# A change to a kernel

A Trainium2 kernel in raw Bass. Each change is traced through the code before it is run; then its result is given, and at the end why.

## The inputs

From the reference program:

~~~python
kernel_name = 'mk_rec_standalone_d1_rec_r8_d3ff70'
_drawn_inputs = setup_inputs
def setup_inputs(seed: int=0):
    np.random.seed(seed)
    _w = jnp.asarray
    def _rec_inputs():
        import jax
        import jax.numpy as jnp
        _rk = jax.random.key(seed)
        r_sae_features = jax.random.uniform(jax.random.fold_in(_rk, 1), (1024, 2048), jnp.float32, 0.0, 1)
        return r_sae_features
    r_sae_features = _rec_inputs()
    def _L0_rec_setup():
        import jax, jax.numpy as jnp
        import numpy as np
        B, N, D, O = (1024, 2048, 512, 512)
        key = jax.random.key(seed)
        ks = jax.random.split(key, 8)
        s = lambda k, shape, scale: jax.random.normal(k, shape, dtype=jnp.float32) * scale
        return {'sae_features': jax.random.uniform(ks[0], (B, N), dtype=jnp.float32), 'emb': s(ks[1], (N, D), 0.02), 'linear_w': s(ks[2], (O, N), 0.01), 'linear_b': s(ks[3], (O,), 0.01), 'mlp1_w': s(ks[4], (D, D), 0.04), 'mlp1_b': s(ks[5], (D,), 0.01), 'mlp2_w': s(ks[6], (O, D), 0.04), 'mlp2_b': s(ks[7], (O,), 0.01)}
    _L0_rec_all = _L0_rec_setup()
    _L0_rec_in = {k: v for k, v in _L0_rec_all.items() if k in ('emb', 'linear_w', 'linear_b', 'mlp1_w', 'mlp1_b', 'mlp2_w', 'mlp2_b')}
    del _L0_rec_all
    return {'r_sae_features': r_sae_features, 'L0_rec_emb': _L0_rec_in['emb'], 'L0_rec_linear_w': _L0_rec_in['linear_w'], 'L0_rec_linear_b': _L0_rec_in['linear_b'], 'L0_rec_mlp1_w': _L0_rec_in['mlp1_w'], 'L0_rec_mlp1_b': _L0_rec_in['mlp1_b'], 'L0_rec_mlp2_w': _L0_rec_in['mlp2_w'], 'L0_rec_mlp2_b': _L0_rec_in['mlp2_b']}
def setup_inputs(seed=0):
    import zlib
    import numpy as np
    out = dict(_drawn_inputs(seed))
    spreads = {}
    factors = {}
    for name, (base, spread) in spreads.items():
        noise = np.random.default_rng([zlib.crc32(name.encode()), seed]).standard_normal(out[name].shape)
        drawn = base * np.exp(spread * noise) if base else spread * noise
        out[name] = jnp.asarray(drawn.astype(out[name].dtype))
    for name, factor in factors.items():
        out[name] = (out[name] * factor).astype(out[name].dtype)
    return out
~~~

## The kernel

This version passes the check below.

~~~python
from contextlib import ExitStack
import concourse.bass as bass
from concourse import mybir
F32 = mybir.dt.float32
F32R = mybir.dt.float32r
ALU = mybir.AluOpType
ACT = mybir.ActivationFunctionType
P = 128
PA, PB, PC, PE_, PD, PF, PG = range(7)
STEPS = 4
SL_STEPS = 7 * STEPS
A12, A21, A11, A22 = range(4)
X_HALVES = {A12: (1, 0), A21: (0, 1), A11: (0, 0), A22: (1, 1)}
W_BLOCKS = {PB: [(1, 0)], PC: [(0, 1), (0, 0)], PD: [(1, 1)], PA: [(0, 0)], PE_: [(1, 1)],
            PF: [(1, 1), (0, 1)], PG: [(1, 0)]}
BANK_SET = {PA: 0, PB: 1, PC: 1, PE_: 0, PD: 1, PF: 0, PG: 0}
FRESH = (PA, PB, PC)
C_AT = {PB: 0, PA: 0, PD: 2, PE_: 2, PC: 6, PF: 6, PG: 4}
RING = 3
def build(nc, xT, emb, linT, w1T, w2T, bias, outT):
    KT, _, B = xT.shape
    D = emb.shape[2]
    DT = D // P
    NB = 512
    H = B // NB
    BANKS = DT * H
    NH = D // 2
    assert BANKS == 8 and H == 2 and KT == 16 and DT == 4
    RESULTS = [(j, 0, NB) for j in range(BANKS - 1)] + [(BANKS - 1, 0, NB // 2), (BANKS - 1, NB // 2, NB)]
    WARM_UPS = 7
    KB = 1024
    with ExitStack() as ctx:
        def sem(name):
            return ctx.enter_context(nc.semaphore(name))
        RING_AT, X_AT, SIG_AT, WRAW_AT, TAU_AT, S_AT, LIN_AT = 0, 48, 112, 128, 152, 168, 184
        base = (nc.sbuf_base + 31) // 32 * 32
        ctx.enter_context(nc.sbuf_tensor("arena", [P, 200 * 256], F32))
        b_sb = ctx.enter_context(nc.sbuf_tensor("b_sb", [P, 3, DT], F32))
        zeros = ctx.enter_context(nc.sbuf_tensor("zeros", [P, NB], mybir.dt.bfloat16))
        def at(name, shape, kb, dt=F32):
            return nc.alloc_sbuf_tensor_at(name, shape, dt, offset=base + kb * KB)
        mov_hi = at("mov_hi", [P, RING * 2, NB], RING_AT, F32R)
        mov_lo = at("mov_lo", [P, RING * 2, NB], RING_AT + 12, F32R)
        sta_hi = at("sta_hi", [P, RING * 2, NB], RING_AT + 24, F32R)
        sta_lo = at("sta_lo", [P, RING * 2, NB], RING_AT + 36, F32R)
        x = at("x", [P, 32, NB], X_AT)
        sig = at("sig", [P, 8, NB], SIG_AT)
        w_raw = at("w_raw", [P, RING * 4, NB], WRAW_AT)
        tau = at("tau", [P, 8, NB], TAU_AT)
        s = at("s", [P, BANKS, NB], S_AT)
        lin = at("lin", [P, BANKS, NB], LIN_AT)
        w1_hi = at("w1_hi", [P, DT, D], X_AT + 32, F32R)
        w1_lo = at("w1_lo", [P, DT, D], X_AT + 40, F32R)
        w2_hi = at("w2_hi", [P, DT, D], X_AT + 48, F32R)
        w2_lo = at("w2_lo", [P, DT, D], X_AT + 56, F32R)
        u_hi = at("u_hi", [P, BANKS, NB], TAU_AT, F32R)
        u_lo = at("u_lo", [P, BANKS, NB], X_AT, F32R)
        h_hi = at("h_hi", [P, BANKS, NB], RING_AT, F32R)
        h_lo = at("h_lo", [P, BANKS, NB], RING_AT + 16, F32R)
        psum = ctx.enter_context(nc.psum_tensor("psum", [P, BANKS, NB], F32))
        x0_loaded = [sem(f"x0_loaded{t}") for t in range(2)]
        e0_loaded = sem("e0_loaded")
        l0_loaded = sem("l0_loaded")
        w0_loaded = sem("w0_loaded")
        x0_hi_ready = sem("x0_hi_ready")
        w0_hi_ready = sem("w0_hi_ready")
        x0_lo_ready = sem("x0_lo_ready")
        w0_lo_ready = sem("w0_lo_ready")
        zeros_ready = sem("zeros_ready")
        x_loaded = [[sem(f"x_loaded{q}{j}") for j in range(STEPS)] for q in range(4)]
        w_loaded = [sem(f"w_loaded{i}") for i in range(RING)]
        xq_loaded = [sem(f"xq_loaded{i}") for i in range(4)]
        eq_loaded = [sem(f"eq_loaded{i}") for i in range(4)]
        w1_loaded = sem("w1_loaded")
        w2_loaded = sem("w2_loaded")
        b_loaded = sem("b_loaded")
        x_hi_ready = sem("x_hi_ready")
        w_hi_ready = sem("w_hi_ready")
        x_lo_ready = sem("x_lo_ready")
        w_lo_ready = sem("w_lo_ready")
        step_done = sem("step_done")
        x_combined = sem("x_combined")
        w_combined = sem("w_combined")
        x_sq_ready = sem("x_sq_ready")
        e_sq_ready = sem("e_sq_ready")
        bank_summed = sem("bank_summed")
        act_evicted = sem("act_evicted")
        dve_evicted = sem("dve_evicted")
        s_squared = sem("s_squared")
        q_summed = sem("q_summed")
        u_ready = sem("u_ready")
        u_hi_ready = sem("u_hi_ready")
        u_lo_ready = sem("u_lo_ready")
        mlp1_summed = sem("mlp1_summed")
        hid_ready = sem("hid_ready")
        hid_hi_ready = sem("hid_hi_ready")
        hid_lo_ready = sem("hid_lo_ready")
        mlp2_summed = sem("mlp2_summed")
        y_ready = sem("y_ready")
        w1_hi_ready = sem("w1_hi_ready")
        w1_lo_ready = sem("w1_lo_ready")
        w2_hi_ready = sem("w2_hi_ready")
        w2_lo_ready = sem("w2_lo_ready")
        stored = sem("stored")
        def slot(n):
            return n % RING * 2
        def w_landed(n):
            return sum(32 * len(W_BLOCKS[m // STEPS]) for m in range(1, n + 1) if m % RING == n % RING)
        def x_part(q, j):
            return x[:, q * 8 + 2 * j:q * 8 + 2 * j + 2, :]
        def sig_part(j):
            return sig[:, 2 * j:2 * j + 2, :]
        def tau_part(j):
            return tau[:, 2 * j:2 * j + 2, :]
        def w_part(n, op):
            at_ = n % RING * 4 + op * 2
            return w_raw[:, at_:at_ + 2, :]
        def x_source(n):
            i, j = divmod(n, STEPS)
            if i in (PC, PE_):
                return sig_part(j)
            return x_part({PA: A11, PB: A12, PD: A12, PF: A11, PG: A22}[i], j)
        def w_source(n):
            i, j = divmod(n, STEPS)
            return tau_part(j) if i in (PC, PE_) else w_part(n, 0)
        def x_combinings(n):
            return sum(m // STEPS in (PC, PE_, PD, PF) for m in range(n + 1))
        def w_combinings(n):
            return sum(m // STEPS in (PC, PE_, PF, PG) for m in range(n + 1))
        def xq_raw(k):
            return x[:, k % 4 * 2:k % 4 * 2 + 2, :]
        def xq_sq(k):
            return x[:, 8 + k % 4 * 2:8 + k % 4 * 2 + 2, :]
        def eq_raw(k):
            return sig[:, k % 4, :]
        def eq_sq(k):
            return sig[:, 4 + k % 4, :]
        def acts(i):
            return sum(4 for p in (PA, PC, PE_, PG) if p <= i)
        def dves(i):
            return sum(4 for p in (PB, PD, PF) if p <= i)
        block = ctx.enter_context(nc.Block())
        @block.sync
        def _(sp):
            def load_x(q, j):
                kh, bh = X_HALVES[q]
                k = kh * 8 + 2 * j
                sp.dma_start(x_part(q, j), xT[k:k + 2, :, bh * NB:(bh + 1) * NB].rearrange("a p n -> p a n")
                             ).then_inc(x_loaded[q][j], 16)
            def load_w(n):
                if n >= RING + 1:
                    sp.wait_ge(w_lo_ready, n - RING)
                elif n == RING:
                    sp.wait_ge(w0_lo_ready, 2)
                i, j = divmod(n, STEPS)
                for op, (kh, nh) in enumerate(W_BLOCKS[i]):
                    k = kh * 8 + 2 * j
                    for src, c0 in ((emb, 0), (linT, NH)):
                        sp.dma_start(w_part(n, op)[:, :, c0:c0 + NH],
                                     src[k:k + 2, :, nh * NH:(nh + 1) * NH].rearrange("a p n -> p a n")
                                     ).then_inc(w_loaded[n % RING], 16)
            for t in range(2):
                sp.dma_start(x[:, A11 * 8 + t, :], xT[t, :, 0:NB]).then_inc(x0_loaded[t], 16)
            for n in range(1, SL_STEPS):
                i, j = divmod(n, STEPS)
                if i == PA:
                    load_x(A11, j)
                if i == PB:
                    load_x(A12, j)
                load_w(n)
                if n == 1:
                    sp.dma_start(b_sb[:], bias).then_inc(b_loaded, 16)
                if 2 <= n < 2 + 2 * STEPS:
                    load_x((A21, A22)[n % 2], (n - 2) // 2)
            def load_q(k):
                if k == 0:
                    sp.wait_ge(x_lo_ready, PD * STEPS + STEPS - 1)
                if k >= 4:
                    sp.wait_ge(x_hi_ready, SL_STEPS + k - 4)
                sp.dma_start(xq_raw(k), xT[k, :, :].rearrange("p (a n) -> p a n", a=2)).then_inc(xq_loaded[k % 4], 16)
                if k >= 4:
                    sp.wait_ge(w_hi_ready, SL_STEPS + k - 4)
                sp.dma_start(eq_raw(k), emb[k, :, :]).then_inc(eq_loaded[k % 4], 16)
            for k in range(4):
                load_q(k)
            sp.wait_ge(w_lo_ready, SL_STEPS - 1)
            sp.dma_start(w_raw[:, 0:DT, :], w1T.rearrange("t p n -> p t n")).then_inc(w1_loaded, 16)
            sp.dma_start(w_raw[:, DT:2 * DT, :], w2T.rearrange("t p n -> p t n")).then_inc(w2_loaded, 16)
            for k in range(4, KT):
                load_q(k)
            for n, (j, c0, c1) in enumerate(RESULTS):
                h, o = divmod(j, DT)
                sp.wait_ge(y_ready, n + 1)
                sp.dma_start(outT[o, :, h * NB + c0:h * NB + c1], lin[:, j, c0:c1]).then_inc(stored, 16)
            sp.wait_ge(stored, 16 * len(RESULTS))
        @block.tensor
        def _(pe):
            def product(bank, sta, st, d, mov, mt, start=False, stop=False, skip=False):
                return nc.tensor.matmul(psum[:, bank, :], sta[:, st, d * P:(d + 1) * P], mov[:, mt, :],
                                        start=start, stop=stop, skip_group_check=skip)
            def three(bank, st, d, mt, start=False, stop=False, skip=False):
                product(bank, sta_hi, st, d, mov_hi, mt, start, skip=skip)
                product(bank, sta_hi, st, d, mov_lo, mt, skip=skip)
                return product(bank, sta_lo, st, d, mov_hi, mt, False, stop, skip=skip)
            pe.wait_ge(zeros_ready, 1)
            for _ in range(WARM_UPS):
                nc.tensor.matmul(psum[:, BANKS - 1, :], zeros[:, 0:P], zeros[:], start=True, stop=True)
            for t in range(2):
                pe.wait_ge(x0_hi_ready, t + 1)
                for d in range(DT):
                    pe.wait_ge(w0_hi_ready, 3 if t else 1 + d // 2)
                    product(d, sta_hi, t, d, mov_hi, t, start=t == 0)
                pe.wait_ge(w0_lo_ready, t + 1)
                for d in range(DT):
                    product(d, sta_lo, t, d, mov_hi, t)
                pe.wait_ge(x0_lo_ready, t + 1)
                for d in range(DT):
                    mm = product(d, sta_hi, t, d, mov_lo, t)
            mm.then_inc(step_done, 1)
            for n in range(1, SL_STEPS):
                i, j = divmod(n, STEPS)
                pe.wait_ge(w_hi_ready, n)
                pe.wait_ge(x_hi_ready, n)
                pe.wait_ge(x_lo_ready, n)
                pe.wait_ge(w_lo_ready, n)
                for d in range(DT):
                    if j == 0 and i in (PE_, PD, PF):
                        pe.wait_ge(act_evicted, acts({PE_: PA, PD: PC, PF: PE_}[i]) - DT + d + 1)
                    if j == 0 and i in (PC, PG):
                        pe.wait_ge(dve_evicted, dves(PB if i == PC else PF) - DT + d + 1)
                    for t in range(2):
                        mm = three(BANK_SET[i] * DT + d, slot(n) + t, d, slot(n) + t,
                                   start=i in FRESH and j == 0 and t == 0,
                                   stop=j == STEPS - 1 and t == 1,
                                   skip=i in (PE_, PD, PF, PG))
                    if d == DT - 1:
                        mm.then_inc(step_done, 1)
                    elif j == STEPS - 1:
                        mm.then_inc(bank_summed, 1)
            def use_for_bank(h, d, k):
                n = SL_STEPS + k
                return three(h * DT + d, slot(n), d, slot(n) + h, start=k == 0, stop=k == KT - 1)
            def wait_q(k):
                pe.wait_ge(w_hi_ready, SL_STEPS + k)
                pe.wait_ge(x_hi_ready, SL_STEPS + k)
                pe.wait_ge(x_lo_ready, SL_STEPS + k)
                pe.wait_ge(w_lo_ready, SL_STEPS + k)
            for k in range(KT - 2):
                wait_q(k)
                for h in (1, 0):
                    for d in range(DT):
                        if k == 0:
                            if h == 1:
                                pe.wait_ge(dve_evicted, dves(PD) - DT + d + 1)
                            else:
                                pe.wait_ge(act_evicted, acts(PG) - DT + d + 1)
                        mm = use_for_bank(h, d, k)
                mm.then_inc(step_done, 1)
            for k in (KT - 2, KT - 1):
                wait_q(k)
                for d in range(DT):
                    mm = use_for_bank(0, d, k)
                    if k == KT - 1:
                        mm.then_inc(q_summed, 1)
            for d in range(DT):
                use_for_bank(1, d, KT - 2)
                use_for_bank(1, d, KT - 1).then_inc(q_summed, 1)
            def mlp_bank(o, w_hi, w_lo, m_hi, m_lo, at_, bank, c0, c1):
                for d in range(DT):
                    for p, (w, m) in enumerate(((w_hi, m_hi), (w_hi, m_lo), (w_lo, m_hi))):
                        mm = nc.tensor.matmul(psum[:, bank, c0:c1], w[:, d, o * P:(o + 1) * P], m[:, at_ + d, c0:c1],
                                              start=d == 0 and p == 0, stop=d == DT - 1 and p == 2)
                return mm
            pe.wait_ge(w1_hi_ready, 1)
            pe.wait_ge(w1_lo_ready, 1)
            for h in range(H):
                pe.wait_ge(u_hi_ready, (h + 1) * DT)
                pe.wait_ge(u_lo_ready, (h + 1) * DT)
                for o in range(DT):
                    mlp_bank(o, w1_hi, w1_lo, u_hi, u_lo, h * DT, h * DT + o, 0, NB).then_inc(mlp1_summed, 1)
            pe.wait_ge(w2_hi_ready, 1)
            pe.wait_ge(w2_lo_ready, 1)
            for j, c0, c1 in RESULTS:
                h, o = divmod(j, DT)
                if (o, c0) == (0, 0):
                    pe.wait_ge(hid_hi_ready, (h + 1) * DT)
                    pe.wait_ge(hid_lo_ready, (h + 1) * DT)
                bank = j
                if c0 > 0:
                    bank = 0
                    pe.wait_ge(y_ready, 1)
                mlp_bank(o, w2_hi, w2_lo, h_hi, h_lo, h * DT, bank, c0, c1).then_inc(mlp2_summed, 1)
        @block.scalar
        def _(eng):
            def leading(n):
                i, j = divmod(n, STEPS)
                if n == RING:
                    eng.wait_ge(step_done, 1)
                elif n > RING:
                    eng.wait_ge(step_done, n - RING + 1)
                if i in (PC, PE_, PF, PG):
                    eng.wait_ge(w_combined, w_combinings(n))
                else:
                    eng.wait_ge(w_loaded[n % RING], w_landed(n))
                nc.scalar.copy(sta_hi[:, slot(n):slot(n) + 2, :], w_source(n)).then_inc(w_hi_ready, 1)
                if i in (PC, PE_, PD, PF):
                    eng.wait_ge(x_combined, x_combinings(n))
                else:
                    eng.wait_ge(x_loaded[{PA: A11, PB: A12, PG: A22}[i]][j], 16)
                nc.scalar.copy(mov_hi[:, slot(n):slot(n) + 2, :], x_source(n)).then_inc(x_hi_ready, 1)
            def evict(i):
                if i == PA:
                    eng.wait_ge(b_loaded, 16)
                for d in range(DT):
                    if d < DT - 1:
                        eng.wait_ge(bank_summed, i * (DT - 1) + d + 1)
                    else:
                        eng.wait_ge(step_done, (i + 1) * STEPS)
                    bank = psum[:, BANK_SET[i] * DT + d, :]
                    j = C_AT[i] + d % 2
                    if d < 2 and i == PG:
                        nc.scalar.activation(s[:, j, :], bank, ACT.Square).then_inc(act_evicted, 1)
                    elif d < 2:
                        nc.scalar.copy(s[:, j, :], bank).then_inc(act_evicted, 1)
                    else:
                        nc.scalar.activation(lin[:, j, :], bank, ACT.Identity, bias=b_sb[:, 0, j % DT:j % DT + 1]
                                             ).then_inc(act_evicted, 1)
            def square_sum(i):
                eng.wait_ge(dve_evicted, dves(i) - 2)
                j = C_AT[i]
                nc.scalar.activation(s[:, j:j + 2, :], s[:, j:j + 2, :], ACT.Square).then_inc(s_squared, 1)
            def squares(k):
                n = SL_STEPS + k
                eng.wait_ge(xq_loaded[k % 4], 16 * (k // 4 + 1))
                if k >= 4:
                    eng.wait_ge(x_lo_ready, n - 4)
                nc.scalar.activation(xq_sq(k), xq_raw(k), ACT.Square).then_inc(x_sq_ready, 1)
                eng.wait_ge(step_done, n - RING + 1)
                nc.scalar.activation(mov_hi[:, slot(n):slot(n) + 2, :], xq_raw(k), ACT.Square).then_inc(x_hi_ready, 1)
                eng.wait_ge(eq_loaded[k % 4], 16 * (k // 4 + 1))
                if k >= 4:
                    eng.wait_ge(w_lo_ready, n - 4)
                nc.scalar.activation(eq_sq(k), eq_raw(k), ACT.Square).then_inc(e_sq_ready, 1)
                nc.scalar.activation(sta_hi[:, slot(n), :], eq_raw(k), ACT.Square).then_inc(w_hi_ready, 1)
            eng.dma_start(w_raw[:, 0, 0:NH], emb[0, :, 0:NH]).then_inc(e0_loaded, 16)
            eng.dma_start(w_raw[:, 0, NH:], linT[0, :, 0:NH]).then_inc(l0_loaded, 16)
            eng.dma_start(w_raw[:, 1, 0:NH], emb[1, :, 0:NH]).then_inc(w0_loaded, 16)
            eng.dma_start(w_raw[:, 1, NH:], linT[1, :, 0:NH]).then_inc(w0_loaded, 16)
            eng.wait_ge(e0_loaded, 16)
            nc.scalar.copy(sta_hi[:, 0, 0:NH], w_raw[:, 0, 0:NH]).then_inc(w0_hi_ready, 1)
            eng.wait_ge(l0_loaded, 16)
            nc.scalar.copy(sta_hi[:, 0, NH:], w_raw[:, 0, NH:]).then_inc(w0_hi_ready, 1)
            eng.wait_ge(w0_loaded, 32)
            nc.scalar.copy(sta_hi[:, 1, :], w_raw[:, 1, :]).then_inc(w0_hi_ready, 1)
            for n in range(1, SL_STEPS + KT):
                if n < SL_STEPS:
                    leading(n)
                else:
                    squares(n - SL_STEPS)
                i, j = divmod(n - 2, STEPS)
                if j == STEPS - 1 and i in (PA, PC, PE_, PG):
                    evict(i)
                i, j = divmod(n - 3, STEPS)
                if j == STEPS - 1 and i in (PB, PD, PF):
                    square_sum(i)
                if n == SL_STEPS + 6:
                    eng.wait_ge(x_lo_ready, SL_STEPS - 1)
                    eng.wait_ge(w1_loaded, 16)
                    nc.scalar.copy(w1_hi[:], w_raw[:, 0:DT, :]).then_inc(w1_hi_ready, 1)
                if n == SL_STEPS + 9:
                    eng.wait_ge(w2_loaded, 16)
                    nc.scalar.copy(w2_hi[:], w_raw[:, DT:2 * DT, :]).then_inc(w2_hi_ready, 1)
            for j in range(BANKS):
                eng.wait_ge(u_ready, j + 1)
                nc.scalar.copy(u_hi[:, j, :], s[:, j, :]).then_inc(u_hi_ready, 1)
            for j in range(BANKS):
                o = j % DT
                eng.wait_ge(mlp1_summed, j + 1)
                nc.scalar.activation(s[:, j, :], psum[:, j, :], ACT.Relu, bias=b_sb[:, 1, o:o + 1], scale=0.5
                                     ).then_inc(hid_ready, 1)
                nc.scalar.activation(h_hi[:, j, :], psum[:, j, :], ACT.Relu, bias=b_sb[:, 1, o:o + 1], scale=0.5
                                     ).then_inc(hid_hi_ready, 1)
        @block.vector
        def _(dve):
            def combine_x(n):
                i, j = divmod(n, STEPS)
                if i == PC:
                    dve.wait_ge(x_loaded[A21][j], 16)
                    dve.wait_ge(x_loaded[A22][j], 16)
                    nc.vector.tensor_tensor(sig_part(j), x_part(A21, j), x_part(A22, j), ALU.add
                                            ).then_inc(x_combined, 1)
                if i == PE_:
                    if j > 0:
                        dve.wait_ge(x_loaded[A11][j], 16)
                    nc.vector.tensor_tensor(sig_part(j), sig_part(j), x_part(A11, j), ALU.subtract
                                            ).then_inc(x_combined, 1)
                if i == PD:
                    nc.vector.tensor_tensor(x_part(A12, j), x_part(A12, j), sig_part(j), ALU.subtract
                                            ).then_inc(x_combined, 1)
                if i == PF:
                    nc.vector.tensor_tensor(x_part(A11, j), x_part(A11, j), x_part(A21, j), ALU.subtract
                                            ).then_inc(x_combined, 1)
            def combine_w(n):
                i, j = divmod(n, STEPS)
                if i not in (PC, PE_, PF, PG):
                    return
                dve.wait_ge(w_loaded[n % RING], w_landed(n))
                if i == PC:
                    out, a, b = tau_part(j), w_part(n, 0), w_part(n, 1)
                elif i == PE_:
                    out, a, b = tau_part(j), w_part(n, 0), tau_part(j)
                elif i == PF:
                    out, a, b = w_part(n, 0), w_part(n, 0), w_part(n, 1)
                else:
                    out, a, b = w_part(n, 0), w_part(n, 0), tau_part(j)
                nc.vector.tensor_tensor(out, a, b, ALU.subtract).then_inc(w_combined, 1)
            def rest(n, w_src, x_src, w_tiles=2):
                dve.wait_ge(w_hi_ready, n)
                hi = sta_hi[:, slot(n):slot(n) + w_tiles, :].bitcast(F32)
                nc.vector.tensor_tensor(sta_lo[:, slot(n):slot(n) + w_tiles, :], w_src, hi, ALU.subtract
                                        ).then_inc(w_lo_ready, 1)
                dve.wait_ge(x_hi_ready, n)
                nc.vector.tensor_tensor(mov_lo[:, slot(n):slot(n) + 2, :], x_src,
                                        mov_hi[:, slot(n):slot(n) + 2, :].bitcast(F32), ALU.subtract
                                        ).then_inc(x_lo_ready, 1)
            def evict(i):
                for d in range(DT):
                    if d < DT - 1:
                        dve.wait_ge(bank_summed, i * (DT - 1) + d + 1)
                    else:
                        dve.wait_ge(step_done, (i + 1) * STEPS)
                    j = C_AT[i] + d % 2
                    dve.wait_ge(act_evicted, acts({PB: PA, PD: PE_, PF: PC}[i]))
                    to = (s if d < 2 else lin)[:, j, :]
                    nc.vector.tensor_tensor(to, to, psum[:, BANK_SET[i] * DT + d, :], ALU.add
                                            ).then_inc(dve_evicted, 1)
            nc.vector.memset(zeros[:], 0.0).then_inc(zeros_ready, 1)
            for t in range(2):
                dve.wait_ge(x0_loaded[t], 16)
                nc.vector.tensor_copy(mov_hi[:, t, :], x[:, A11 * 8 + t, :]).then_inc(x0_hi_ready, 1)
                dve.wait_ge(w0_hi_ready, 2 + t)
                nc.vector.tensor_tensor(sta_lo[:, t, :], w_raw[:, t, :], sta_hi[:, t, :].bitcast(F32), ALU.subtract
                                        ).then_inc(w0_lo_ready, 1)
                dve.wait_ge(x0_hi_ready, t + 1)
                nc.vector.tensor_tensor(mov_lo[:, t, :], x[:, A11 * 8 + t, :], mov_hi[:, t, :].bitcast(F32),
                                        ALU.subtract).then_inc(x0_lo_ready, 1)
            for n in range(1, SL_STEPS + KT):
                if n + 1 < SL_STEPS:
                    combine_w(n + 1)
                    combine_x(n + 1)
                if n < SL_STEPS:
                    rest(n, w_source(n), x_source(n))
                else:
                    k = n - SL_STEPS
                    dve.wait_ge(e_sq_ready, k + 1)
                    dve.wait_ge(x_sq_ready, k + 1)
                    dve.wait_ge(w_hi_ready, n)
                    nc.vector.tensor_tensor(sta_lo[:, slot(n), :], eq_sq(k), sta_hi[:, slot(n), :].bitcast(F32),
                                            ALU.subtract).then_inc(w_lo_ready, 1)
                    dve.wait_ge(x_hi_ready, n)
                    nc.vector.tensor_tensor(mov_lo[:, slot(n):slot(n) + 2, :], xq_sq(k),
                                            mov_hi[:, slot(n):slot(n) + 2, :].bitcast(F32), ALU.subtract
                                            ).then_inc(x_lo_ready, 1)
                i, j = divmod(n - 2, STEPS)
                if j == STEPS - 1 and i in (PB, PD, PF):
                    evict(i)
                if n == SL_STEPS + 6:
                    dve.wait_ge(w1_hi_ready, 1)
                    nc.vector.tensor_tensor(w1_lo[:], w_raw[:, 0:DT, :], w1_hi[:].bitcast(F32), ALU.subtract
                                            ).then_inc(w1_lo_ready, 1)
                if n == SL_STEPS + 9:
                    dve.wait_ge(w2_hi_ready, 1)
                    nc.vector.tensor_tensor(w2_lo[:], w_raw[:, DT:2 * DT, :], w2_hi[:].bitcast(F32), ALU.subtract
                                            ).then_inc(w2_lo_ready, 1)
            dve.wait_ge(s_squared, 3)
            dve.wait_ge(act_evicted, acts(PG))
            for h in range(H):
                for d in range(DT):
                    j = h * DT + d
                    dve.wait_ge(q_summed, j + 1)
                    nc.vector.tensor_tensor(s[:, j, :], s[:, j, :], psum[:, j, :], ALU.subtract
                                            ).then_inc(u_ready, 1)
                for d in range(DT):
                    j = h * DT + d
                    dve.wait_ge(u_hi_ready, j + 1)
                    nc.vector.tensor_tensor(u_lo[:, j, :], s[:, j, :], u_hi[:, j, :].bitcast(F32), ALU.subtract
                                            ).then_inc(u_lo_ready, 1)
            for j in range(BANKS):
                dve.wait_ge(hid_ready, j + 1)
                dve.wait_ge(hid_hi_ready, j + 1)
                nc.vector.tensor_tensor(h_lo[:, j, :], s[:, j, :], h_hi[:, j, :].bitcast(F32), ALU.subtract
                                        ).then_inc(hid_lo_ready, 1)
            for n, (j, c0, c1) in enumerate(RESULTS):
                o, bank = j % DT, j if c0 == 0 else 0
                dve.wait_ge(mlp2_summed, n + 1)
                nc.vector.scalar_tensor_tensor(out=lin[:, j, c0:c1], in0=psum[:, bank, c0:c1],
                                               scalar=b_sb[:, 2, o:o + 1], in1=lin[:, j, c0:c1],
                                               op0=ALU.add, op1=ALU.add).then_inc(y_ready, 1)
def kernel(r_sae_features, L0_rec_emb, L0_rec_linear_w, L0_rec_linear_b, L0_rec_mlp1_w, L0_rec_mlp1_b,
           L0_rec_mlp2_w, L0_rec_mlp2_b):
    import numpy as np
    import concourse.bacc as bacc
    from concourse.bass_utils import run_bass_kernel_spmd
    def tiled(a):
        a = np.ascontiguousarray(a)
        return a.reshape(a.shape[0] // P, P, a.shape[1])
    x = np.asarray(r_sae_features)
    biases = np.stack([np.asarray(b) for b in (L0_rec_linear_b, L0_rec_mlp1_b, L0_rec_mlp2_b)])
    O = biases.shape[1]
    arrays = {
        "xT": tiled(x.T),
        "emb": tiled(np.asarray(L0_rec_emb)),
        "linT": tiled(np.asarray(L0_rec_linear_w).T),
        "w1T": tiled(np.asarray(L0_rec_mlp1_w).T),
        "w2T": tiled(np.asarray(L0_rec_mlp2_w).T),
        "bias": np.ascontiguousarray(biases.reshape(3, O // P, P).transpose(2, 0, 1)),
    }
    nc = bacc.Bacc("TRN2", target_bir_lowering=False, num_devices=1)
    ins = [nc.dram_tensor(n, a.shape, mybir.dt.from_np(a.dtype), kind="ExternalInput").ap() for n, a in arrays.items()]
    outT = nc.dram_tensor("outT", (O // P, P, x.shape[0]), F32, kind="ExternalOutput").ap()
    build(nc, *ins, outT)
    r = run_bass_kernel_spmd(nc, [arrays], core_ids=[0])
    return np.ascontiguousarray(r.results[0]["outT"].reshape(O, x.shape[0]).T)
~~~

## The check

Each version is built for the chip and then run in the instruction-level simulator with its race detector on. The run must end, and the outputs must be finite and agree with the reference within bounds. A version can fail by a data race, a semaphore race, a deadlock, NaN or inf, wrong values, a read of memory that it has not written, or a refusal by the build. The simulator fills memory that was never written with NaN and refuses most reads of bytes that still belong to an earlier tile. The race detector takes semaphore waits and drains, with what follows from them, as order. Queue order serves between TensorE's matmuls and transposes, except in the row-tile case below; on another engine it does not order a compute instruction's write after an earlier compute instruction's read, whatever the distance. It also counts as data races, when nothing orders them, two engines on one PSUM bank and 32-partition quadrant, reads included; two matmuls from different row tiles of one tiling mode into one bank and quadrant; and two Pool instructions in which different Q7 cores both read or both write the same 16 partitions, the cores being counted from each operand's start partition. A wait on an engine's compute instruction covers its earlier compute instructions. Most reads of SBUF or PSUM bytes last written under another tensor's name are refused, padding included.

## Change 1, to the kernel above

~~~diff
--- before.py
+++ after.py
@@ -159,8 +159,9 @@
                         sp.dma_start(w_part(n, op)[:, :, c0:c0 + NH],
                                      src[k:k + 2, :, nh * NH:(nh + 1) * NH].rearrange("a p n -> p a n")
                                      ).then_inc(w_loaded[n % RING], 16)
-            for t in range(2):
-                sp.dma_start(x[:, A11 * 8 + t, :], xT[t, :, 0:NB]).then_inc(x0_loaded[t], 16)
+            sp.dma_start(x[:, A11 * 8, :], xT[0, :, 0:NB]).then_inc(x0_loaded[0], 16)
+            sp.dma_start(w_raw[:, 0, NH:], linT[0, :, 0:NH]).then_inc(l0_loaded, 16)
+            sp.dma_start(w_raw[:, 1, 0:NH], emb[1, :, 0:NH]).then_inc(w0_loaded, 16)
             for n in range(1, SL_STEPS):
                 i, j = divmod(n, STEPS)
                 if i == PA:
@@ -217,7 +218,21 @@
                 for d in range(DT):
                     mm = product(d, sta_hi, t, d, mov_lo, t)
             mm.then_inc(step_done, 1)
-            for n in range(1, SL_STEPS):
+            pe.wait_ge(w_hi_ready, 1)
+            pe.wait_ge(x_hi_ready, 1)
+            for d in range(DT):
+                for t in range(2):
+                    product(d, sta_hi, slot(1) + t, d, mov_hi, slot(1) + t)
+            pe.wait_ge(w_lo_ready, 1)
+            for d in range(DT):
+                for t in range(2):
+                    product(d, sta_lo, slot(1) + t, d, mov_hi, slot(1) + t)
+            pe.wait_ge(x_lo_ready, 1)
+            for d in range(DT):
+                for t in range(2):
+                    mm = product(d, sta_hi, slot(1) + t, d, mov_lo, slot(1) + t)
+            mm.then_inc(step_done, 1)
+            for n in range(2, SL_STEPS):
                 i, j = divmod(n, STEPS)
                 pe.wait_ge(w_hi_ready, n)
                 pe.wait_ge(x_hi_ready, n)
@@ -303,6 +318,8 @@
                 else:
                     eng.wait_ge(w_loaded[n % RING], w_landed(n))
                 nc.scalar.copy(sta_hi[:, slot(n):slot(n) + 2, :], w_source(n)).then_inc(w_hi_ready, 1)
+                if n == 1:
+                    return
                 if i in (PC, PE_, PD, PF):
                     eng.wait_ge(x_combined, x_combinings(n))
                 else:
@@ -343,8 +360,7 @@
                 nc.scalar.activation(eq_sq(k), eq_raw(k), ACT.Square).then_inc(e_sq_ready, 1)
                 nc.scalar.activation(sta_hi[:, slot(n), :], eq_raw(k), ACT.Square).then_inc(w_hi_ready, 1)
             eng.dma_start(w_raw[:, 0, 0:NH], emb[0, :, 0:NH]).then_inc(e0_loaded, 16)
-            eng.dma_start(w_raw[:, 0, NH:], linT[0, :, 0:NH]).then_inc(l0_loaded, 16)
-            eng.dma_start(w_raw[:, 1, 0:NH], emb[1, :, 0:NH]).then_inc(w0_loaded, 16)
+            eng.dma_start(x[:, A11 * 8 + 1, :], xT[1, :, 0:NB]).then_inc(x0_loaded[1], 16)
             eng.dma_start(w_raw[:, 1, NH:], linT[1, :, 0:NH]).then_inc(w0_loaded, 16)
             eng.wait_ge(e0_loaded, 16)
             nc.scalar.copy(sta_hi[:, 0, 0:NH], w_raw[:, 0, 0:NH]).then_inc(w0_hi_ready, 1)
@@ -414,26 +430,26 @@
                 else:
                     out, a, b = w_part(n, 0), w_part(n, 0), tau_part(j)
                 nc.vector.tensor_tensor(out, a, b, ALU.subtract).then_inc(w_combined, 1)
-            def rest(n, w_src, x_src, w_tiles=2):
+            def rest_w(n, source):
                 dve.wait_ge(w_hi_ready, n)
-                hi = sta_hi[:, slot(n):slot(n) + w_tiles, :].bitcast(F32)
-                nc.vector.tensor_tensor(sta_lo[:, slot(n):slot(n) + w_tiles, :], w_src, hi, ALU.subtract
+                hi = sta_hi[:, slot(n):slot(n) + 2, :].bitcast(F32)
+                nc.vector.tensor_tensor(sta_lo[:, slot(n):slot(n) + 2, :], source, hi, ALU.subtract
                                         ).then_inc(w_lo_ready, 1)
+            def rest_x(n, source):
                 dve.wait_ge(x_hi_ready, n)
-                nc.vector.tensor_tensor(mov_lo[:, slot(n):slot(n) + 2, :], x_src,
-                                        mov_hi[:, slot(n):slot(n) + 2, :].bitcast(F32), ALU.subtract
+                hi = mov_hi[:, slot(n):slot(n) + 2, :].bitcast(F32)
+                nc.vector.tensor_tensor(mov_lo[:, slot(n):slot(n) + 2, :], source, hi, ALU.subtract
                                         ).then_inc(x_lo_ready, 1)
-            def evict(i):
-                for d in range(DT):
-                    if d < DT - 1:
-                        dve.wait_ge(bank_summed, i * (DT - 1) + d + 1)
-                    else:
-                        dve.wait_ge(step_done, (i + 1) * STEPS)
-                    j = C_AT[i] + d % 2
-                    dve.wait_ge(act_evicted, acts({PB: PA, PD: PE_, PF: PC}[i]))
-                    to = (s if d < 2 else lin)[:, j, :]
-                    nc.vector.tensor_tensor(to, to, psum[:, BANK_SET[i] * DT + d, :], ALU.add
-                                            ).then_inc(dve_evicted, 1)
+            def evict(i, d):
+                if d < DT - 1:
+                    dve.wait_ge(bank_summed, i * (DT - 1) + d + 1)
+                else:
+                    dve.wait_ge(step_done, (i + 1) * STEPS)
+                j = C_AT[i] + d % 2
+                dve.wait_ge(act_evicted, acts({PB: PA, PD: PE_, PF: PC}[i]))
+                to = (s if d < 2 else lin)[:, j, :]
+                nc.vector.tensor_tensor(to, to, psum[:, BANK_SET[i] * DT + d, :], ALU.add
+                                        ).then_inc(dve_evicted, 1)
             nc.vector.memset(zeros[:], 0.0).then_inc(zeros_ready, 1)
             for t in range(2):
                 dve.wait_ge(x0_loaded[t], 16)
@@ -444,26 +460,35 @@
                 dve.wait_ge(x0_hi_ready, t + 1)
                 nc.vector.tensor_tensor(mov_lo[:, t, :], x[:, A11 * 8 + t, :], mov_hi[:, t, :].bitcast(F32),
                                         ALU.subtract).then_inc(x0_lo_ready, 1)
-            for n in range(1, SL_STEPS + KT):
+            dve.wait_ge(x_loaded[A11][1], 16)
+            nc.vector.tensor_copy(mov_hi[:, slot(1):slot(1) + 2, :], x_source(1)).then_inc(x_hi_ready, 1)
+            rest_w(1, w_source(1))
+            rest_x(1, x_source(1))
+            for n in range(2, SL_STEPS):
+                i, j = divmod(n - 2, STEPS)
+                ended = j == STEPS - 1 and i in (PB, PD, PF)
                 if n + 1 < SL_STEPS:
                     combine_w(n + 1)
+                if ended:
+                    evict(i, 0)
+                if n + 1 < SL_STEPS:
                     combine_x(n + 1)
-                if n < SL_STEPS:
-                    rest(n, w_source(n), x_source(n))
-                else:
-                    k = n - SL_STEPS
-                    dve.wait_ge(e_sq_ready, k + 1)
-                    dve.wait_ge(x_sq_ready, k + 1)
-                    dve.wait_ge(w_hi_ready, n)
-                    nc.vector.tensor_tensor(sta_lo[:, slot(n), :], eq_sq(k), sta_hi[:, slot(n), :].bitcast(F32),
-                                            ALU.subtract).then_inc(w_lo_ready, 1)
-                    dve.wait_ge(x_hi_ready, n)
-                    nc.vector.tensor_tensor(mov_lo[:, slot(n):slot(n) + 2, :], xq_sq(k),
-                                            mov_hi[:, slot(n):slot(n) + 2, :].bitcast(F32), ALU.subtract
-                                            ).then_inc(x_lo_ready, 1)
-                i, j = divmod(n - 2, STEPS)
-                if j == STEPS - 1 and i in (PB, PD, PF):
-                    evict(i)
+                if ended:
+                    evict(i, 1)
+                rest_w(n, w_source(n))
+                if ended:
+                    evict(i, 2)
+                rest_x(n, x_source(n))
+                if ended:
+                    evict(i, 3)
+            for n in range(SL_STEPS, SL_STEPS + KT):
+                k = n - SL_STEPS
+                dve.wait_ge(e_sq_ready, k + 1)
+                dve.wait_ge(x_sq_ready, k + 1)
+                dve.wait_ge(w_hi_ready, n)
+                nc.vector.tensor_tensor(sta_lo[:, slot(n), :], eq_sq(k), sta_hi[:, slot(n), :].bitcast(F32),
+                                        ALU.subtract).then_inc(w_lo_ready, 1)
+                rest_x(n, xq_sq(k))
                 if n == SL_STEPS + 6:
                     dve.wait_ge(w1_hi_ready, 1)
                     nc.vector.tensor_tensor(w1_lo[:], w_raw[:, 0:DT, :], w1_hi[:].bitcast(F32), ALU.subtract
~~~

### Trace

1. The hunks, in diff order.
 - SP prologue: `xT[0]` goes into x tile 0 (`x0_loaded[0]`), `linT[0]` into `w_raw[:, 0, NH:]` (`l0_loaded`), and `emb[1]` into `w_raw[:, 1, 0:NH]` (`w0_loaded`).
 - PE: step 1 leaves the loop and becomes three passes over banks 0..3 at slot(1)=2, with a `step_done` increment. The loop now starts at 2.
 - ACT `leading`: returns at n == 1 after the `sta_hi` copy, so it gives no `x_hi_ready` increment there.
 - ACT prologue: issues `emb[0]`, `xT[1]` (`x0_loaded[1]`) and the `linT[1]` half of tile 1.
 - DVE: `rest` becomes `rest_w` and `rest_x`, and `evict` takes one d.
 - DVE main: `mov_hi` of step 1 is copied by DVE with `x_hi_ready`, the loop is split at SL_STEPS, and evictions interleave with combine and rest.

2. Prologue loads. Are all bytes still loaded once? w_raw tile 0 gets its low half from ACT and its high half from SP. Tile 1 gets its low half from SP and its high half from ACT. x tiles 0 and 1 come from SP and ACT. `w0_loaded` receives 16 + 16 from two queues, and its only wait is `eng.wait_ge(w0_loaded, 32)`, the full total, so no partial value can pass it. `x0_loaded[1]` and `l0_loaded` each have one DMA and one wait at 16. DMAs may be issued from SP and ACT alike. This closes.

3. PE step 1 arithmetic. `slot(1)` = 2, so tiles 2 and 3 are used. The products are hi·hi, lo·hi and hi·lo for t = 0, 1 over d = 0..3, which is the same set of 24 matmuls as before. No start is given, and step 0 started banks 0..3 with `start=t == 0`. Step 1 is not the last step of PA (j = 3 is), so no stop or `bank_summed` is due. `step_done` reaches 2 after step 1, and ACT's n = 4 waits for 2. The counts agree.

4. Legality of the new copy. `nc.vector.tensor_copy(mov_hi[:, slot(1):slot(1) + 2, :], x_source(1))` is F32 to F32R in SBUF, the form already used for step 0. The source x tiles 2, 3 is covered by `dve.wait_ge(x_loaded[A11][1], 16)`, filled by `load_x(A11, 1)` at n = 1. This closes.

5. Who increments `x_hi_ready` now? The first is DVE for n = 1. ACT's `leading(n)` gives the rest, for n = 2..27, and then `squares` continues. Before the change ACT alone incremented it, so value v meant mov_hi of steps 1..v. The question is whether ACT's increment for n = 2 can come before DVE's for n = 1.
 ACT at n = 2: the RING test (3) is not met, so there is no `step_done` wait. It waits for `w_loaded[2]` and `x_loaded[A11][2]`. Both are DMAs that SP issues at n = 2, and `load_w(2)` has no wait because n < RING. The loop body between `leading(1)` and `leading(2)` evicts nothing. ACT's earlier waits are `e0_loaded`, `l0_loaded`, `w0_loaded` and `w_loaded[1]`, none of which depends on DVE. Hence nothing orders ACT's increment after DVE's copy.

6. Which waits does that touch? On PE, `pe.wait_ge(x_hi_ready, 1)` precedes reads of `mov_hi` tiles 2, 3. With ACT's n = 2 increment first, the value 1 is met while DVE may not have written those tiles. On DVE, `rest_x(1)` has `dve.wait_ge(x_hi_ready, n)` with n = 1, meant for the completion of its own preceding copy. It can be met by the same ACT increment. Issue order on the DVE queue does not help: the Trainium skill's Vector engine page says that the flush between operations does not make a same-engine read after a write safe.

7. Could another line close it for PE? The step 1 first pass has only `w_hi_ready` ≥ 1 (ACT's copy) and the `x_hi_ready` wait. Step 0's waits `x0_hi_ready`, `w0_lo_ready` and `x0_lo_ready` cover DVE instructions before the new copy, not the copy itself. `w_lo_ready` ≥ 1 comes after the first pass; a completed `rest_w(1)` would cover the earlier copy, but the hi·hi matmuls are already issued. So this stays open.
 By time the DVE copy is likely earlier, since its load is queued before step 2's loads and ACT must first do two weight copies. That makes the values probably right in one run, but it is no order by wait.

8. Does later use repair itself? `x_hi_ready` ≥ 2 at PE n = 2 could be met by ACT's 2 and 3, since `leading(3)` waits only for `step_done` 1. By then PE has passed `x_lo_ready` 1 and `w_lo_ready` 1, which carry DVE's copy. The first waits at value 1 remain exposed.

9. Interleaved evictions, first trip n = 9 (PB). `evict(1, 0..2)` wait for `bank_summed` 4, 5, 6, and `evict(1, 3)` waits for `step_done` 8. Steps up to 7 need only rests up to 7, given earlier. `act_evicted` ≥ 4 comes from ACT at n = 5. PE step 8 waits for `dve_evicted` 1..4, which DVE gives at n = 9. ACT's `leading(9)` needs `step_done` 7 and `leading(10)` needs 8, both free of the eviction. No cycle.
 At n = 21 (PD), `act_evicted` ≥ 12 comes from ACT's evict of PE_ at n = 17. At n = 25 (PF), ≥ 8 is long met. ACT's `square_sum(PB)` at n = 10 needs `dve_evicted` 2, given before `rest_w(9)`. PF's eviction falls at 25, inside the loop that ends at 27.

10. Tail loop, n = 28..43. `rest_x(n, xq_sq(k))` is the same write as before, after the `x_sq_ready` wait. The w1 and w2 lines at n = 34 and 37 stay in it. No eviction is lost, since the last is at n = 25.

11. Weighing. The loads, counts, bank groups and deadlock checks close. The open fault is `x_hi_ready`, incremented by DVE for step 1 and by ACT for step 2 without order, while PE and DVE wait for value 1. Different increments can meet those waits on any schedule, whichever comes first in simulated time. The forecast is a semaphore race at the first `x_hi_ready` ≥ 1 wait. A data race on `mov_hi` tiles 2, 3 would be its consequence and ranks second.

Verdict before the run: it fails with a semaphore race (chance of passing: 8 in 100).

### Result

The version failed with a semaphore race.

~~~text
SemaphoreRace: Activation (I-1776) increments semaphore 140:x_hi_ready from 1 to 2 and is not ordered after DVE (I-2142)'s wait for it >= 1, which can be met by DVE (I-2138) (incremented it to 1) and also by this update: on hardware the wait may pass after either.
~~~

## Trying a fix

Steps 5 and 6 found it. DVE (I-2138) is the `tensor_copy` for step 1, DVE (I-2142) waits at `dve.wait_ge(x_hi_ready, n)` in `rest_x(1)`, and Activation (I-1776) is likely the `mov_hi` copy of `leading(2)`. A repair must order that increment after DVE's.

~~~diff
--- before.py
+++ after.py
@@ -321,4 +321,6 @@
                 if n == 1:
                     return
+                if n == 2:
+                    eng.wait_ge(x_hi_ready, 1)
                 if i in (PC, PE_, PD, PF):
                     eng.wait_ge(x_combined, x_combinings(n))
~~~

The added wait can be met only by DVE's copy, since ACT has not yet incremented `x_hi_ready`. ACT's later increments then come after the one that the waits of PE and DVE for 1 count, and the totals stay as they were. DVE's copy needs only loads and `w0_hi_ready` 3, which ACT gives earlier, so no cycle forms. The remaining risk is a second fault that the race hid, perhaps in the interleaved evictions, whose counts close when retraced. Chance of passing: 91 in 100.

The patched version passed the check.

The run confirms the wait and finds no second fault; the patched version was not run on a chip. It cures the fault, but ACT's step 2 copy into `mov_hi` now waits for DVE's step 1 copy, an overlap given up though the tiles differ. The forecast's "needs only loads and `w0_hi_ready` 3" is false: DVE's queue also waits for its own `x0_hi_ready` 1 and 2. The try's "must order that increment after DVE's" is too strict: a semaphore of its own for DVE's copy, with the waits and counts changed to match, would also remove the race. No run tested the other hunks alone.

## Why change 1 failed

An increment that a wait did not count is safe when it is ordered after the wait, or after the increments that the wait counted. The message applies this rule, and ACT's increment met neither condition. In the original kernel ACT alone incremented `x_hi_ready`.

A chip could be harmed: PE could read `mov_hi` tiles 2 and 3 before the copy lands. DVE's own read in `rest_x(1)` is not ordered by its wait either. The subtraction of `rest_w(1)` stands between that read and the copy, and the Trainium skill's Vector engine page reports that one intervening operation removed the stale read where it was measured. How often either timing occurs was not measured.

The trace in hindsight. Steps 5 and 6 decided it, and step 6 names both exposed waits at value 1.

False: steps 1 and 2, "x tile 0" and "x tiles 0 and 1". `A11` is 2, so `A11 * 8` gives tiles 16 and 17. Step 4, "source x tiles 2, 3": `x_part(A11, 1)` is tiles 18 and 19 (tiles 2 and 3 are right for `mov_hi`). Step 8, "`leading(3)` waits only for `step_done` 1": it also waits for `w_loaded[0]` and `x_loaded[A11][3]`. None alters the finding.

Step 7's timing estimate was a guess. The patched version keeps the interleaved evictions, the split loads and the three-pass step 1, and passed with them together.

To carry over. When one instruction of a counted sequence moves to another engine, check whether the old engine still increments the same semaphore. If it does, each of its equal increments that a wait does not count must be ordered after that wait or after the increments that the wait counts, unless the waiting engine already knows those complete by another wait or an explicit drain; otherwise a wait at a low value may be met by the wrong one. A separate semaphore avoids the question.
